# Decayed linear-memory attention layer with a top-two mixture of eight experts

A Trainium2 kernel in raw Bass, and a series of changes to it. Each change is traced through the code, then its result is given.

Stage one takes 16 chunks of 128 tokens from both batch rows through a software pipeline in which `step(n, par)` works on chunks n to n - 5 and loads chunk n + 1. Seven steps are peeled in front, `Fori` runs four trips of two steps, and steps 15 to 21 follow as plain code. Rows with token number and gates go to `sent_rows` by indirect DMA, and stage two runs 39 tiles of 256 rows through the experts and adds the results into `out` with accumulating indirect DMAs. Every engine has its own stream, and semaphore counts that grow by a fixed amount per chunk or tile order the accesses of both stages, including those between two instructions of one engine. Inside `Fori` the awaited counts are register values computed from the loop variable.

## The inputs

The reference program's inputs, by name, type and shape:

~~~text
L0_attn_out: float32 [2, 2048, 256]
L0_attn_W_write: float32 [256, 256]
L0_attn_W_read: float32 [256, 256]
L0_attn_decay: float32 [4]
L0_attn_log_alpha: float32 [4]
L0_ffn_gate_w: float32 [8, 256]
L0_ffn_w1: float32 [1024, 8, 256]
L0_ffn_b1: float32 [8, 1024]
L0_ffn_w2: float32 [256, 8, 1024]
L0_ffn_b2: float32 [8, 256]
~~~

## The kernel

This version passes the check below. Parts that the changes do not touch are left out, as marked.

~~~python
from contextlib import ExitStack
import numpy as np
import concourse.bass as bass
from concourse import mybir
F32 = mybir.dt.float32
F16 = mybir.dt.float16
BF16 = mybir.dt.bfloat16
I32 = mybir.dt.int32
U32 = mybir.dt.uint32
ALU = mybir.AluOpType
ACT = mybir.ActivationFunctionType
AX = mybir.AxisListType
P = 128
B, T, D = 2, 2048, 256
H, HD = 4, 64
E, F = 8, 1024
KD = D // P
MF = F // P
NCH = T // P
TOK = B * T
EPS = 1e-5
TILE = 256
CAP = TOK + TILE
NT = (2 * TOK + E * (TILE - 1)) // TILE
ROW = D + E + 1
WSCALE = 64.0
PIECE = 1024
NPIECE = E * 4
EW = 4 * 2 * PIECE
LAG = 5
PEEL1 = LAG + 2
CONST = {}
# ... lines 33 to 38 left out
NCONST = _at
# ... lines 40 to 43 left out
    def put(name, value):
        a, w = CONST[name]
        c[:, a:a + w] = value
# ... lines 47 to 60 left out
def build(nc, x, w_write, w_read, decay, log_alpha, gate_w, experts, b1, b2, const, out):
    with ExitStack() as ctx:
        def sb(name, shape, dt=F32):
            return ctx.enter_context(nc.sbuf_tensor(name, shape, dt))
        def sem(name):
            return ctx.enter_context(nc.semaphore(name))
        sent = nc.dram_tensor("sent_rows", (E * CAP + TILE, ROW), F32, kind="Internal").ap()
# ... lines 68 to 70 left out
        def const_of(name, rows=P):
            a, w = CONST[name]
            return consts[0:rows, a:a + w]
# ... lines 74 to 101 left out
        ARENA = 16128
        arena = sb("arena", [P, ARENA])
        at = [0]
        def carve(words):
            a = at[0]
            at[0] += words
            assert at[0] <= ARENA, at[0]
            return arena[:, a:a + words]
# ... lines 110 to 142 left out
        def small(w, dt=F32):
            a = small_at[0]
            small_at[0] += w
            v = tiny[:, a:a + w]
            return v if dt == F32 else v.bitcast(dt)
# ... lines 148 to 166 left out
        psum = ctx.enter_context(nc.psum_tensor("psum", [P, 8, 512], F32))
        ps_xT = psum[:, 0, :].rearrange("p (b k t) -> p b k t", b=2, k=KD)
        ps_mT = psum[:, 1, :].rearrange("p (b k t) -> p b k t", b=2, k=KD)
        ps_rank = psum[:, 0, 0:B * E].rearrange("p (b e) -> p b e", b=B)
        ps_total = psum[:, 0, B * E:B * E + E]
        ps_logit = psum[:, 1, 0:B * E].rearrange("p (b e) -> p b e", b=B)
        ps_val = psum[:, 2, :].rearrange("p (b d) -> p b d", b=2)
# ... lines 174 to 179 left out
        ps_y = psum[:, 4:8, 0:D].rearrange("p (s c) d -> p s c d", s=2)
        const_in = sem("const_in")
        setup_act = sem("setup_act")
        setup_dve = sem("setup_dve")
        setup_pool = sem("setup_pool")
        x_in = [sem(f"x_in{s}") for s in range(2)]
        w_in = sem("w_in")
        row_out = [sem(f"row_out{s}") for s in range(2)]
        x1_out = [sem(f"x1_out{s}") for s in range(2)]
        zrow_out = sem("zrow_out")
        S = {n: sem(n) for n in (
            "stats1_done", "moments1_done", "ve1_done", "rs1_done", "xn_done", "xT_ps", "xT_done", "xcol_done",
            "res_done", "keys_done", "queries_done", "val_ps", "val_done", "score_ps", "score_done",
            "read_ps", "read_done", "readcol_done", "state_ps", "state_done", "faded_done", "proj_ps",
            "x1_done", "stats2_done", "moments2_done", "ve2_done", "rs2_done", "xm_done", "hi_done", "lo_done",
            "mT_ps", "mT_done", "logit_ps", "logit_done", "top_done", "top_at_done", "shifted_done", "exp_done",
            "pick_done", "mask_done", "esum_done", "rsum_done", "masked_done", "rank_ps", "slots_done",
            "picked_done", "slot_i_done", "base_done", "gates_done", "token_done", "whi_done", "wlo_done")}
        carrier = [sem("carrier_dve"), sem("carrier_pool")]
        table_done = sem("table_done")
        table_step = sem("table_step")
        pad_out = sem("pad_out")
        b2_in = sem("b2_in")
        tile_ld = [sem(f"tile_ld{s}") for s in range(2)]
        S2 = {n: sem(n) for n in ("tileT_ps", "tileT_done", "prep_done", "wcur_done", "h_ps", "act_done",
                                  "hhi_done", "split_done", "l2_done", "ybias_done", "yout_done")}
        added = sem("added")
        block = ctx.enter_context(nc.Block())
        def is_int(n):
            return isinstance(n, int)
        def active(n, lag):
            return not is_int(n) or 0 <= n - lag < NCH
        def reached(eng, name, n):
            if not is_int(n) or n >= 0:
                eng.wait_ge(S[name], n + 1)
        def plainly(eng, *waits):
            for s, v in waits:
                if not is_int(v) or v > 0:
                    eng.wait_ge(s, v)
            if any(not is_int(v) for s, v in waits):
                eng.sem_inc(carrier[eng is nc.gpsimd], 1)
        def loaded(eng, slot_sem, n, par, each=16):
            if not is_int(n) or n >= 0:
                eng.wait_ge(slot_sem, (n - par) * (each // 2) + each)
        def stage_one(eng, step):
            for n in range(PEEL1):
                step(n, n % 2)
            trips = (NCH - 1 - PEEL1) // 2
            with eng.Fori(0, trips) as j:
                step(2 * j + PEEL1, PEEL1 % 2)
                step(2 * j + PEEL1 + 1, (PEEL1 + 1) % 2)
            for n in range(PEEL1 + 2 * trips, NCH + LAG + 1):
                step(n, n % 2)
        def stored(eng):
            for s in range(2):
                eng.wait_ge(x1_out[s], 16 * NCH // 2)
            eng.wait_ge(zrow_out, 16)
        def res_of(n):
            a = (n % 4) * (B * D)
            v = res[:, a:a + B * D] if is_int(a) else res[:, bass.ds(a, B * D)]
            return v.rearrange("p (b d) -> p b d", b=B)
        def both(rows, n):
            v = rows[0:B * T, :].rearrange("(b t) d -> t b d", b=B)
            return v[n * P:(n + 1) * P] if is_int(n) else v[bass.ds(n * P, P)]
        def stage_two(eng, step):
            step(-1, 1)
            step(0, 0)
            step(1, 1)
            trips = (NT - 4) // 2
            with eng.Fori(0, trips) as j:
                step(2 * j + 2, 0)
                step(2 * j + 3, 1)
            for i in range(2 + 2 * trips, NT + 1):
                step(i, i % 2)
        def has(i):
            return not is_int(i) or 0 <= i < NT
        def came(eng, name, i, per=1, k=None):
            if not is_int(i) or i >= 0:
                eng.wait_ge(S2[name], i * per + (per if k is None else k + 1))
        @block.sync
        def _(sp):
# ... lines 261 to 273 left out
            def load_x(n, par):
                reached(sp, "res_done", n - 2)
                reached(sp, "xn_done", n - 2)
                sp.dma_start(xt[:, par], both(x_rows, n)).then_inc(x_in[par], 16)
            load_x(0, 0)
            def step(n, par):
                if active(n + 1, 0):
                    load_x(n + 1, 1 - par)
                if active(n, 0):
                    reached(sp, "whi_done", n - 1)
                    reached(sp, "wlo_done", n - 1)
                    src = experts[2 * n:2 * n + 2] if is_int(n) else experts[bass.ds(2 * n, 2)]
                    sp.dma_start(staged, src.rearrange("a p w -> p a w")).then_inc(w_in, 16)
                if active(n, 3):
                    m = n - 3
                    reached(sp, "x1_done", m)
                    if active(n, 1):
                        reached(sp, "res_done", m + 2)
                    sp.dma_start(both(out, m), res_of(m)).then_inc(x1_out[1 - par], 16)
            stage_one(sp, step)
            sp.wait_ge(setup_pool, 3)
            sp.dma_start(out[TOK:TOK + TILE, :].rearrange("(p c) d -> p (c d)", c=2), zrow).then_inc(zrow_out, 16)
            sp.wait_ge(setup_dve, 12)
            sp.dma_start(sent[E * CAP:E * CAP + TILE, :].rearrange("(p c) w -> p (c w)", c=2),
                         pad[:].rearrange("p c w -> p (c w)")).then_inc(pad_out, 16)
            sp.wait_ge(table_done, 1)
            for s in range(2):
                sp.wait_ge(row_out[s], 64 * NCH // 2)
            reached(sp, "gates_done", NCH - 1)
            stored(sp)
            sp.dma_start(b2_all, b2.rearrange("(a e) d -> a (e d)", a=1).to_broadcast([P, E * D])).then_inc(b2_in, 16)
# ... lines 305 to 309 left out
            def load_tile(i, par):
                came(sp, "tileT_ps", i - 2)
                came(sp, "prep_done", i - 2)
                at_i = tile_row_i[0:1, i:i + 1] if is_int(i) else tile_row_i[0:1, bass.ds(i, 1)]
                r = sp.value_load(at_i, min_val=0, max_val=E * CAP)
                sp.dma_start(tile_in[:, par].rearrange("p c w -> p (c w)"),
                             sent[bass.ds(r, TILE), :].rearrange("(p c) w -> p (c w)", c=2)).then_inc(tile_ld[par], 16)
            def step2(i, par):
                if has(i + 2):
                    load_tile(i + 2, par)
            load_tile(0, 0)
            stage_two(sp, step2)
        @block.gpsimd
        def _(pool):
            pool.memset(minus_half[:], -0.5).then_inc(setup_pool, 1)
            pool.memset(zcol[:], 0.0)
            pool.memset(state[:], 0.0)
            pool.memset(readsT[:, 0, :, :, 0:1], 0.0).then_inc(setup_pool, 1)
            pool.memset(zrow, 0.0).then_inc(setup_pool, 1)
            pool.wait_ge(setup_pool, 1)
            def step(n, par):
                if active(n, 2):
                    m = n - 2
                    reached(pool, "xcol_done", m)
                    reached(pool, "xT_done", m)
                    if is_int(m) and m == 0:
                        pool.wait_ge(setup_act, 8)
                    reached(pool, "read_ps", m - 1)
                    for b in range(B):
                        last = pool.tensor_tensor(queries[:, b], xnT[:, par, b, :, 1:P + 1], decayQ[:], ALU.mult)
                    last.then_inc(S["queries_done"], 1)
                for lag, moments, ve, rs, got, mid, end, used in (
                        (0, moments1, ve1, rs1, "moments1_done", "ve1_done", "rs1_done", "xn_done"),
                        (3, moments2, ve2, rs2, "moments2_done", "ve2_done", "rs2_done", "xm_done")):
                    if active(n, lag):
                        m = n - lag
                        plainly(pool, (S[got], m + 1))
                        pool.tensor_scalar(ve, moments[:, :, 1], EPS, None, ALU.add).then_inc(S[mid], 1)
                        reached(pool, mid, m)
                        reached(pool, used, m - 1)
                        pool.tensor_tensor(rs, ve, minus_half[:].to_broadcast([P, B]), ALU.pow).then_inc(S[end], 1)
                if active(n, 2):
                    m = n - 2
                    reached(pool, "state_done", m - 1)
                    for b in range(B):
                        last = pool.tensor_tensor(faded[:, b], state[:, b],
                                                  decayC[:].unsqueeze(2).to_broadcast([P, KD, P]), ALU.mult)
                    last.then_inc(S["faded_done"], 1)
                if active(n, 0):
                    reached(pool, "xn_done", n)
                    loaded(pool, x_in[par], n, par)
                    loaded(pool, x1_out[par], n - 4, par)
                    pool.tensor_tensor(res_of(n), xt[:, par], xn[:, par], ALU.add).then_inc(S["res_done"], 1)
                if active(n, 1):
                    m = n - 1
# ... lines 365 to 371 left out
                if active(n, 4):
                    m = n - 4
                    reached(pool, "hi_done", m)
                    words = row[:, par, :, 0:D].bitcast(F16)
                    pool.tensor_tensor(words[:, :, D:2 * D], xm[:, par], words[:, :, 0:D],
                                       ALU.subtract).then_inc(S["lo_done"], 1)
                if active(n, 5):
                    m, mp = n - 5, 1 - par
                    if is_int(m) and m == 0:
                        pool.wait_ge(setup_dve, 12)
                    src = token_i[:, 2 * m:2 * m + 2] if is_int(m) else token_i[:, bass.ds(2 * m, 2)]
                    pool.tensor_copy(row[:, mp, :, ROW - 1].bitcast(I32), src).then_inc(S["token_done"], 1)
                    plainly(pool, *((S[name], m + 1) for name in
                                    ("token_done", "lo_done", "hi_done", "gates_done", "slot_i_done")))
                    for b in range(B):
                        for k in range(2):
                            at_bk = slot_i[:, 2 * b + k:2 * b + k + 1]
                            pool.indirect_dma_start(
                                out=sent, out_offset=bass.IndirectOffsetOnAxis(ap=at_bk, axis=0),
                                in_=row[:, mp, b, :], in_offset=None).then_inc(row_out[mp], 16)
            stage_one(pool, step)
            stored(pool)
            def step2(i, par):
                if has(i - 1):
                    for c in range(2):
                        plainly(pool, (S2["yout_done"], (i - 1) * 2 + c + 1), (added, (i - 1) * 32 + c * 16))
                        pool.indirect_dma_start(
                            out=out, out_offset=bass.IndirectOffsetOnAxis(ap=tok_cur[:, 1 - par, c:c + 1], axis=0),
                            in_=yout[:, 1 - par, c], in_offset=None, compute_op=ALU.add).then_inc(added, 16)
            stage_two(pool, step2)
            pool.wait_ge(added, 32 * NT)
        @block.scalar
        def _(a):
            a.wait_ge(const_in, 16 * 11)
            a.activation(gam[:], rates[:], ACT.Exp, scale=-1.0).then_inc(setup_act, 1)
            a.wait_ge(setup_dve, 2)
            a.activation(lng[:], gam[:], ACT.Ln).then_inc(setup_act, 1)
            a.wait_ge(setup_act, 2)
# ... lines 410 to 419 left out
            def split_high(n, half):
                if half == 0:
                    a.wait_ge(w_in, 16 * n + 16)
                o = (2 * n + half) * (2 * PIECE)
                dst = weights[:, o:o + PIECE] if is_int(o) else weights[:, bass.ds(o, PIECE)]
                ins = a.activation(dst, staged[:, half], ACT.Copy, scale=WSCALE)
                if half:
                    ins.then_inc(S["whi_done"], 1)
            def step(n, par):
                if active(n, 1):
                    m = n - 1
                    reached(a, "xT_ps", m)
                    reached(a, "score_ps", m - 2)
                    reached(a, "val_ps", m - 2)
                    reached(a, "queries_done", m - 2)
                    a.activation(xnT[:, 1 - par, :, :, 0:P].rearrange("p b k t -> p (b k) t"),
                                 ps_xT.rearrange("p b k t -> p (b k) t"), ACT.Copy).then_inc(S["xT_done"], 1)
                if (active(n, 1) and n - 1 != 0) if is_int(n) else True:
                    a.activation(xnT[:, par, :, :, P:P + 1].rearrange("p b k t -> p (b k) t"),
                                 ps_xT[:, :, :, 0:1].rearrange("p b k t -> p (b k) t"),
                                 ACT.Copy).then_inc(S["xcol_done"], 1)
                if is_int(n) and n - 1 == NCH:
                    a.activation(xnT[:, par, :, :, P:P + 1].rearrange("p b k t -> p (b k) t"),
                                 zcol[:], ACT.Copy).then_inc(S["xcol_done"], 1)
                if active(n, 4):
                    m = n - 4
                    reached(a, "mT_ps", m)
                    reached(a, "logit_ps", m - 1)
                    a.activation(xmT.rearrange("p b k t -> p (b k t)"), ps_mT.rearrange("p b k t -> p (b k t)"),
                                 ACT.Copy).then_inc(S["mT_done"], 1)
                if active(n, 5):
                    m = n - 5
                    reached(a, "shifted_done", m)
                    a.activation(shifted, shifted, ACT.Exp).then_inc(S["exp_done"], 1)
                if active(n, 0):
                    split_high(n, 0)
                if active(n, 2):
                    m = n - 2
                    reached(a, "val_ps", m)
                    reached(a, "state_ps", m - 1)
                    reached(a, "read_ps", m - 1)
                    a.activation(vals, ps_val, ACT.Copy).then_inc(S["val_done"], 1)
                if active(n, 4):
                    m = n - 4
                    reached(a, "xm_done", m)
                    loaded(a, row_out[par], m - 2, par, 64)
                    a.activation(row[:, par, :, 0:D].bitcast(F16)[:, :, 0:D], xm[:, par],
                                 ACT.Copy).then_inc(S["hi_done"], 1)
                if active(n, 0):
                    split_high(n, 1)
                if active(n, 2):
                    m = n - 2
                    reached(a, "read_ps", m)
                    reached(a, "proj_ps", m - 1)
                    a.activation(readsT[:, par, :, :, 1:P + 1].rearrange("p b k t -> p (b k) t"),
                                 ps_read.rearrange("p b k t -> p (b k) t"), ACT.Copy).then_inc(S["read_done"], 1)
                    a.activation(readsT[:, 1 - par, :, :, 0:1].rearrange("p b k t -> p (b k) t"),
                                 ps_read[:, :, :, P - 1:P].rearrange("p b k t -> p (b k) t"),
                                 ACT.Copy).then_inc(S["readcol_done"], 1)
            stage_one(a, step)
            a.wait_ge(table_done, 1)
            def gelu(i, par, pair):
                s = pair % 2
                came(a, "h_ps", i, 4, pair)
                if pair == 0:
                    came(a, "prep_done", i)
                if pair >= 2:
                    came(a, "split_done", i, 4, pair - 2)
                else:
                    came(a, "split_done", i - 1, 4, pair + 2)
                for m in range(2):
                    mm = 2 * pair + m
                    last = a.activation(act[:, s, m * TILE:(m + 1) * TILE], ps_h[:, s, m], ACT.Gelu_apprx_tanh,
                                        scale=1.0 / WSCALE, bias=b1_cur[:, par, mm:mm + 1])
                last.then_inc(S2["act_done"], 1)
            def step2(i, par):
                if has(i):
                    gelu(i, par, 0)
                if has(i - 1):
                    for c in range(2):
                        came(a, "ybias_done", i - 1, 2, c)
                        a.activation(yout[:, 1 - par, c], yout[:, 1 - par, c], ACT.Copy,
                                     scale=gate_cur[:, 1 - par, c:c + 1]).then_inc(S2["yout_done"], 1)
                if has(i):
                    gelu(i, par, 1)
                if has(i + 1):
                    came(a, "tileT_ps", i + 1)
                    came(a, "h_ps", i - 1, 4, 3)
                    a.activation(tileT[:, 1 - par].rearrange("p k t -> p (k t)"),
                                 ps_tileT.rearrange("p k t -> p (k t)"), ACT.Copy).then_inc(S2["tileT_done"], 1)
                if has(i):
                    gelu(i, par, 2)
                    gelu(i, par, 3)
            stage_two(a, step2)
        @block.vector
        def _(v):
            v.wait_ge(setup_act, 1)
            v.tensor_scalar(gam[:], gam[:], 1.0, None, ALU.add).then_inc(setup_dve, 1)
            v.wait_ge(setup_dve, 1)
            v.reciprocal(gam[:], gam[:]).then_inc(setup_dve, 1)
            v.memset(ones16[:], 1.0).then_inc(setup_dve, 1)
            v.tensor_copy(base[:], const_of("region")).then_inc(setup_dve, 1)
            v.tensor_copy(token_i[:], const_of("token")).then_inc(setup_dve, 1)
            v.memset(pad[:], 0.0).then_inc(setup_dve, 1)
            v.wait_ge(setup_dve, 6)
            for c in range(2):
                a0 = CONST["padtoken"][0] + c
                v.tensor_copy(pad[:, c, ROW - 1:ROW].bitcast(I32), consts[:, a0:a0 + 1]).then_inc(setup_dve, 1)
            v.wait_ge(setup_act, 3)
            for side in range(2):
                for k in range(KD):
                    v.tensor_tensor(decayM[:, side, k, :], decayM[:, side, k, :], before, ALU.mult).then_inc(setup_dve, 1)
            v.wait_ge(setup_dve, 12)
            def split_low(n, half):
                if half == 0:
                    reached(v, "whi_done", n)
                    v.wait_ge(w_in, 16 * n + 16)
                o = (2 * n + half) * (2 * PIECE)
                hi = weights[:, o:o + PIECE] if is_int(o) else weights[:, bass.ds(o, PIECE)]
                lo = weights[:, o + PIECE:o + 2 * PIECE] if is_int(o) else weights[:, bass.ds(o + PIECE, PIECE)]
                ins = v.scalar_tensor_tensor(out=lo, in0=staged[:, half], scalar=WSCALE, in1=hi, op0=ALU.mult,
                                             op1=ALU.subtract)
                if half:
                    ins.then_inc(S["wlo_done"], 1)
            def step(n, par):
                if active(n, 5):
                    m = n - 5
                    plainly(v, (S["logit_done"], m + 1))
                    for b in range(B):
                        last = v.max(top[:, b], logit[:, b])
                    last.then_inc(S["top_done"], 1)
                if active(n, 0):
                    plainly(v, (x_in[par], (n - par) * 8 + 16))
                    for b in range(B):
                        last = v.bn_stats(stats1[:, b], xt[:, par, b])
                    last.then_inc(S["stats1_done"], 1)
                if active(n, 5):
                    reached(v, "top_done", m)
                    v.tensor_tensor(shifted, logit, top[:, :, 0:1].to_broadcast([P, B, E]),
                                    ALU.subtract).then_inc(S["shifted_done"], 1)
                    for b in range(B):
                        last = v.max_index(top_at[:, b], top[:, b], logit[:, b])
                    last.then_inc(S["top_at_done"], 1)
                if active(n, 0):
                    plainly(v, (S["stats1_done"], n + 1), (S["ve1_done"], n))
                    for b in range(B):
                        last = v.bn_aggr(moments1[:, b], stats1[:, b])
                    last.then_inc(S["moments1_done"], 1)
                if active(n, 5):
                    reached(v, "top_at_done", m)
                    v.tensor_tensor(pick[:], const_of("experts").unsqueeze(1).unsqueeze(1).to_broadcast([P, B, 2, E]),
                                    top_at[:, :, 0:2].unsqueeze(3).to_broadcast([P, B, 2, E]),
                                    ALU.is_equal).then_inc(S["pick_done"], 1)
                if active(n, 3):
                    m = n - 3
                    reached(v, "proj_ps", m)
                    reached(v, "res_done", m)
                    v.tensor_tensor(res_of(m), ps_proj, res_of(m), ALU.add).then_inc(S["x1_done"], 1)
                if active(n, 5):
                    m = n - 5
                    reached(v, "pick_done", m)
                    reached(v, "rank_ps", m - 1)
                    v.tensor_tensor(mask[:], pick[:, :, 0], pick[:, :, 1], ALU.add).then_inc(S["mask_done"], 1)
                if active(n, 3):
                    m = n - 3
                    plainly(v, (S["x1_done"], m + 1))
                    for b in range(B):
                        last = v.bn_stats(stats2[:, b], res_of(m)[:, b])
                    last.then_inc(S["stats2_done"], 1)
                if active(n, 0):
                    reached(v, "rs1_done", n)
                    reached(v, "xT_ps", n - 2)
                    reached(v, "keys_done", n - 2)
                    reached(v, "res_done", n - 2)
                    for b in range(B):
                        last = v.tensor_scalar(xn[:, par, b], xt[:, par, b], moments1[:, b, 0:1], rs1[:, b:b + 1],
                                               ALU.subtract, ALU.mult)
                    last.then_inc(S["xn_done"], 1)
                if active(n, 3):
                    m = n - 3
                    plainly(v, (S["stats2_done"], m + 1), (S["ve2_done"], m))
                    for b in range(B):
                        last = v.bn_aggr(moments2[:, b], stats2[:, b])
                    last.then_inc(S["moments2_done"], 1)
                if active(n, 2):
                    m = n - 2
                    reached(v, "score_ps", m)
                    reached(v, "read_ps", m - 1)
                    for b in range(B):
                        last = v.tensor_tensor(scores[:, b].rearrange("p s k t -> p s (k t)"), ps_score[:, :, b],
                                               decayM[:].rearrange("p s k t -> p s (k t)"), ALU.mult)
                    last.then_inc(S["score_done"], 1)
                if active(n, 0):
                    split_low(n, 0)
                if active(n, 3):
                    m = n - 3
                    reached(v, "rs2_done", m)
                    reached(v, "mT_ps", m - 2)
                    reached(v, "lo_done", m - 2)
                    for b in range(B):
                        last = v.tensor_scalar(xm[:, 1 - par, b], res_of(m)[:, b], moments2[:, b, 0:1],
                                               rs2[:, b:b + 1], ALU.subtract, ALU.mult)
                    last.then_inc(S["xm_done"], 1)
                if active(n, 5):
                    m, mp = n - 5, 1 - par
                    reached(v, "exp_done", m)
                    v.tensor_reduce(esum, shifted, AX.X, ALU.add).then_inc(S["esum_done"], 1)
                    reached(v, "mask_done", m)
                    v.tensor_tensor(masked, shifted, mask[:], ALU.mult).then_inc(S["masked_done"], 1)
                    reached(v, "rank_ps", m)
                    reached(v, "base_done", m - 1)
                    v.tensor_tensor(slots, ps_rank, base[:].unsqueeze(1).to_broadcast([P, B, E]),
                                    ALU.add).then_inc(S["slots_done"], 1)
                    reached(v, "esum_done", m)
                    v.reciprocal(rsum, esum).then_inc(S["rsum_done"], 1)
                    reached(v, "slots_done", m)
                    v.tensor_tensor(base[:], ps_total, base[:], ALU.add).then_inc(S["base_done"], 1)
                    v.tensor_tensor(picked[:], pick[:], slots.unsqueeze(2).to_broadcast([P, B, 2, E]),
                                    ALU.mult).then_inc(S["picked_done"], 1)
                    reached(v, "rsum_done", m)
                    reached(v, "masked_done", m)
                    reached(v, "lo_done", m)
                    v.tensor_tensor(row[:, mp, :, D:D + E], masked, rsum.unsqueeze(2).to_broadcast([P, B, E]),
                                    ALU.mult).then_inc(S["gates_done"], 1)
                    loaded(v, row_out[par], m - 1, par, 64)
                    reached(v, "picked_done", m)
                    with nc.allow_low_precision(reason="whole numbers below 2**24"):
                        v.tensor_reduce(slot_i, picked[:].rearrange("p b k e -> p (b k) e"), AX.X,
                                        ALU.add).then_inc(S["slot_i_done"], 1)
                if active(n, 2):
                    m = n - 2
# ... lines 651 to 653 left out
                    for side in range(2):
                        d = slice(side * HD, (side + 1) * HD)
                        last = v.tensor_tensor(state[d, :, :, d].rearrange("p b k i -> p (b k) i"),
                                               ps_state[d, :, :, d].rearrange("p b k i -> p (b k) i"),
                                               faded[d, :, :, d].rearrange("p b k i -> p (b k) i"), ALU.add)
                    last.then_inc(S["state_done"], 1)
                if active(n, 4):
                    m = n - 4
                    reached(v, "logit_ps", m)
                    reached(v, "top_at_done", m - 1)
                    v.tensor_copy(logit, ps_logit).then_inc(S["logit_done"], 1)
                if active(n, 0):
                    split_low(n, 1)
            stage_one(v, step)
            count = [0]
            def link(ins):
                count[0] += 1
                ins.then_inc(table_step, 1)
                v.wait_ge(table_step, count[0])
            cnt, tiles, ends = (tab[:, i * E:(i + 1) * E] for i in range(3))
            t_exp, t_end, t_off, t_row, t_cl, t_tmp = (tab[:, 3 * E + i * NT:3 * E + (i + 1) * NT] for i in range(6))
            J = TOK // TILE
            tileno = const_of("tile", 1)
            reached(v, "base_done", NCH - 1)
            v.tensor_copy(pad_row_i, base[0:1, :])
            link(v.tensor_tensor(cnt, base[0:1, :], const_of("region", 1), ALU.subtract))
            c3 = cmp[:, 0:E * J].rearrange("p (e j) -> p e j", e=E)
            link(v.tensor_tensor(c3, cnt.unsqueeze(2).to_broadcast([1, E, J]),
                                 const_of("step", 1).unsqueeze(1).to_broadcast([1, E, J]), ALU.is_gt))
            link(v.tensor_reduce(tiles, c3, AX.X, ALU.add))
            c4 = cmp[:, 0:E * E].rearrange("p (e j) -> p e j", e=E)
            link(v.tensor_tensor(c4, tiles.unsqueeze(1).to_broadcast([1, E, E]),
# ... lines 686 to 706 left out
            def split(i, pair):
                s = pair % 2
                came(v, "act_done", i, 4, pair)
                if pair >= 2:
                    came(v, "l2_done", i, 4, pair - 2)
                else:
                    came(v, "l2_done", i - 1, 4, pair + 2)
                hi = h_hi[:, s].rearrange("p m t -> p (m t)")
                v.tensor_copy(hi, act[:, s]).then_inc(S2["hhi_done"], 1)
                came(v, "hhi_done", i, 4, pair)
                v.tensor_tensor(h_lo[:, s].rearrange("p m t -> p (m t)"), act[:, s], hi,
                                ALU.subtract).then_inc(S2["split_done"], 1)
            def step2(i, par):
                if has(i + 1):
                    at_i = tile_exp_i[0:1, i + 1:i + 2] if is_int(i) else tile_exp_i[0:1, bass.ds(i + 1, 1)]
                    e = v.value_load(at_i, min_val=0, max_val=E - 1)
                def fetch(part):
                    w = 2 * PIECE
                    v.tensor_copy(wcur[:, 1 - par, part * w:(part + 1) * w],
                                  weights[:, bass.ds(e * EW + part * w, w)]).then_inc(S2["wcur_done"], 1)
                if has(i):
                    split(i, 0)
                if has(i - 1):
                    for c in range(2):
                        came(v, "l2_done", i - 1, 4)
                        if is_int(i) and i == 1:
                            v.wait_ge(b2_in, 16)
                        if not is_int(i) or i >= 3:
                            v.wait_ge(added, (i - 2) * 32)
                        v.scalar_tensor_tensor(out=yout[:, 1 - par, c], in0=ps_y[:, 1 - par, c], scalar=1.0 / WSCALE,
                                               in1=b2_cur[:, 1 - par], op0=ALU.mult,
                                               op1=ALU.add).then_inc(S2["ybias_done"], 1)
                for part in range(4):
                    if has(i + 1):
                        if part == 0:
                            came(v, "l2_done", i - 1, 4)
                        fetch(part)
                    if has(i) and part < 3:
                        split(i, part + 1)
                if has(i + 1):
                    v.wait_ge(tile_ld[1 - par], ((i + 1) - (1 - par)) * 8 + 16)
                    if is_int(i) and i == -1:
                        v.wait_ge(b2_in, 16)
                    came(v, "yout_done", i - 1, 2)
                    came(v, "ybias_done", i - 1, 2)
                    if not is_int(i) or i >= 1:
                        v.wait_ge(added, i * 32)
                    v.tensor_copy(b1_cur[:, 1 - par], b1T[:].rearrange("p e m -> p (e m)")[:, bass.ds(e * MF, MF)])
                    v.tensor_copy(b2_cur[:, 1 - par], b2_all[:, bass.ds(e * D, D)])
                    for c in range(2):
                        v.tensor_copy(gate_cur[:, 1 - par, c:c + 1], tile_in[:, 1 - par, c, bass.ds(e + D, 1)])
                    v.tensor_copy(tok_cur[:, 1 - par], tile_in[:, 1 - par, :, ROW - 1].bitcast(I32)).then_inc(
                        S2["prep_done"], 1)
            stage_two(v, step2)
        @block.tensor
        def _(pe):
            pe.wait_ge(const_in, 16 * 11)
            pe.wait_ge(setup_act, 8)
            pe.wait_ge(setup_dve, 12)
            pe.wait_ge(setup_pool, 2)
            def step(n, par):
                if active(n, 1):
# ... lines 769 to 822 left out
                if active(n, 5):
# ... lines 824 to 831 left out
                    pe.matmul(ps_total, ones16[:], mask[:, 0], start=True, stop=False)
                    pe.matmul(ps_total, ones16[:], mask[:, 1], start=False, stop=True).then_inc(S["rank_ps"], 1)
                if active(n, 2):
                    m = n - 2
# ... lines 836 to 860 left out
            def first(i, par, pair):
# ... lines 862 to 869 left out
                for mm in range(2):
                    m = 2 * pair + mm
                    n = 0
                    for k in range(KD):
                        for lo, part in ((0, k), (0, KD + k), (1, k)):
                            last = pe.matmul(ps_h[:, s, mm], w1_of(par, k, lo, m), tileT[:, par, part],
                                             start=(n == 0), stop=(n == 3 * KD - 1))
                            n += 1
                last.then_inc(S2["h_ps"], 1)
            def second(i, par, pair):
                s = pair % 2
# ... lines 881 to 883 left out
                for mm in range(2):
                    m = 2 * pair + mm
                    for c in range(2):
                        hh = h_hi[:, s, mm, c * P:(c + 1) * P]
                        hl = h_lo[:, s, mm, c * P:(c + 1) * P]
                        for n, (lhs, lo) in enumerate(((hh, 0), (hh, 1), (hl, 0))):
                            last = pe.matmul(ps_y[:, par, c], lhs, w2_of(par, m, lo), start=(m == 0 and n == 0),
                                             stop=(m == MF - 1 and n == 2))
                last.then_inc(S2["l2_done"], 1)
            def step2(i, par):
                if has(i):
                    first(i, par, 0)
                if has(i - 1):
                    second(i - 1, 1 - par, 3)
                if has(i):
                    first(i, par, 1)
                if has(i + 1):
                    pe.wait_ge(tile_ld[1 - par], ((i + 1) - (1 - par)) * 8 + 16)
                    came(pe, "tileT_done", i)
                    for part in range(4):
                        for c in range(2):
                            words = tile_in[:, 1 - par, c, 0:D].bitcast(F16)
                            last = pe.transpose(ps_tileT[:, part, c * P:(c + 1) * P],
                                                words[:, part * P:(part + 1) * P], ident16[:])
                    last.then_inc(S2["tileT_ps"], 1)
                if has(i):
                    second(i, par, 0)
                    first(i, par, 2)
                    second(i, par, 1)
                    first(i, par, 3)
                    second(i, par, 2)
            stage_two(pe, step2)
def kernel(L0_attn_out, L0_attn_W_write, L0_attn_W_read, L0_attn_decay, L0_attn_log_alpha,
# ... lines 917 to 936 left out
    args = [nc.dram_tensor(f"in_{n}", v.shape, mybir.dt.from_np(v.dtype), kind="ExternalInput").ap()
            for n, v in arrays.items()]
    out = nc.dram_tensor("out", (TOK + TILE, D), F32, kind="ExternalOutput").ap()
# ... lines 940 to 943 left out
~~~

## The check

Each version is built for the chip and then run in the instruction-level simulator with its race detector on. The run must end, and the outputs must be finite and agree with the reference within bounds. A version can fail by a data race (a PSUM bank conflict among them), a semaphore race, a deadlock, NaN or inf, wrong values, a read of memory that it has not written, or a refusal by the build. The simulator fills memory that was never written with NaN and refuses most reads of bytes that still belong to an earlier tile.

## Change 1, to the kernel above

This one passes the check and is taken as given; a later change starts from it.

~~~diff
--- before.py
+++ after.py
@@ -195,7 +195,6 @@
             "mT_ps", "mT_done", "logit_ps", "logit_done", "top_done", "top_at_done", "shifted_done", "exp_done",
             "pick_done", "mask_done", "esum_done", "rsum_done", "masked_done", "rank_ps", "slots_done",
             "picked_done", "slot_i_done", "base_done", "gates_done", "token_done", "whi_done", "wlo_done")}
-        carrier = [sem("carrier_dve"), sem("carrier_pool")]
         table_done = sem("table_done")
         table_step = sem("table_step")
         pad_out = sem("pad_out")
@@ -213,11 +212,11 @@
             if not is_int(n) or n >= 0:
                 eng.wait_ge(S[name], n + 1)
         def plainly(eng, *waits):
+            waits = [(s, v if is_int(v) else eng.snap(v)) for s, v in waits if not is_int(v) or v > 0]
+            if any(not is_int(v) for s, v in waits):
+                eng.wait_ge(setup_pool, 1)
             for s, v in waits:
-                if not is_int(v) or v > 0:
-                    eng.wait_ge(s, v)
-            if any(not is_int(v) for s, v in waits):
-                eng.sem_inc(carrier[eng is nc.gpsimd], 1)
+                eng.wait_ge(s, v)
         def loaded(eng, slot_sem, n, par, each=16):
             if not is_int(n) or n >= 0:
                 eng.wait_ge(slot_sem, (n - par) * (each // 2) + each)
~~~

## Change 2, on top of change 1

~~~diff
--- before.py
+++ after.py
@@ -380,8 +380,12 @@
                         pool.wait_ge(setup_dve, 12)
                     src = token_i[:, 2 * m:2 * m + 2] if is_int(m) else token_i[:, bass.ds(2 * m, 2)]
                     pool.tensor_copy(row[:, mp, :, ROW - 1].bitcast(I32), src).then_inc(S["token_done"], 1)
-                    plainly(pool, *((S[name], m + 1) for name in
-                                    ("token_done", "lo_done", "hi_done", "gates_done", "slot_i_done")))
+                    reached(pool, "token_done", m)
+                    reached(pool, "lo_done", m)
+                    reached(pool, "hi_done", m)
+                    reached(pool, "gates_done", m)
+                    reached(pool, "slot_i_done", m)
+                    pool.wait_ge(setup_pool, 1)
                     for b in range(B):
                         for k in range(2):
                             at_bk = slot_i[:, 2 * b + k:2 * b + k + 1]
@@ -393,7 +397,10 @@
             def step2(i, par):
                 if has(i - 1):
                     for c in range(2):
-                        plainly(pool, (S2["yout_done"], (i - 1) * 2 + c + 1), (added, (i - 1) * 32 + c * 16))
+                        came(pool, "yout_done", i - 1, 2, c)
+                        if not (is_int(i) and i == 1 and c == 0):
+                            pool.wait_ge(added, (i - 1) * 32 + c * 16)
+                        pool.wait_ge(setup_pool, 1)
                         pool.indirect_dma_start(
                             out=out, out_offset=bass.IndirectOffsetOnAxis(ap=tok_cur[:, 1 - par, c:c + 1], axis=0),
                             in_=yout[:, 1 - par, c], in_offset=None, compute_op=ALU.add).then_inc(added, 16)
~~~

The change replaces the two `plainly` calls ahead of the Pool engine's indirect DMAs with `reached`, `came` and a wait on `added`, each group closed by a constant wait on `setup_pool`. Two things are to be checked: whether the waits on `yout_done` and `added` reach the same counts in peeled and looped steps, and whether `indirect_dma_start` can follow register waits with only that constant wait between.

`came(pool, "yout_done", i - 1, 2, c)` waits for (i - 1) * 2 + c + 1. The Activation engine raises `yout_done` once per half tile, two per tile, so this is the half that the DMA reads. For `added`, 2(i - 1) + c accumulating DMAs come earlier at 16 each, which gives `(i - 1) * 32 + c * 16`. Peeled i = 1 with c = 0 would wait for 0; the new condition skips it, and the version it starts from dropped it by `v > 0`. In the loop, i = 2 to 35, both waits are always emitted. In stage one each `reached` gives m + 1, with m at least 0 under `active(n, 5)`. All counts are unchanged.

A DMA does not wait on semaphores itself; the issuing sequencer does so before dispatch. The register waits therefore hold the Pool stream, and the constant one follows. `pool.wait_ge(setup_pool, 1)` was passed once during setup, so it is met at once. `indirect_dma_start` is issued only after all of them, the wait on `token_done` for the Pool engine's own write into `row` included.

Verdict: it passes the check.

Result: the version passed the check.

## Change 3, to the kernel above

~~~diff
--- before.py
+++ after.py
@@ -343,7 +343,8 @@
                         (3, moments2, ve2, rs2, "moments2_done", "ve2_done", "rs2_done", "xm_done")):
                     if active(n, lag):
                         m = n - lag
-                        plainly(pool, (S[got], m + 1))
+                        pool.wait_ge(setup_pool, 1)
+                        reached(pool, got, m)
                         pool.tensor_scalar(ve, moments[:, :, 1], EPS, None, ALU.add).then_inc(S[mid], 1)
                         reached(pool, mid, m)
                         reached(pool, used, m - 1)
~~~

The change replaces the `plainly` call before the Pool engine's `tensor_scalar` that writes `ve` with a constant wait on `setup_pool` followed by `reached` on the moments semaphore. Two things are to be checked: whether that `tensor_scalar` can directly follow a register-valued wait with no `carrier` increment between, and whether `reached` waits for the same count of `moments1_done` and `moments2_done` in every step.

The new pair is `pool.wait_ge(setup_pool, 1)` and then `reached(pool, got, m)`. In the loop the second has a register count, and `pool.tensor_scalar` comes next. Two lines further down `reached(pool, used, m - 1)` also has a register count, and `pool.tensor_tensor(rs, ...)` follows it directly. A wait is handled by the sequencer alone, which passes on the next instruction only when the count is there, so no increment is needed in between. The constant wait is met at once: the Pool engine passed `pool.wait_ge(setup_pool, 1)` before its first step.

For lags 0 and 3, `active(n, lag)` keeps a peeled m in 0 to 15. `plainly` waited for m + 1, which is at least 1 and was never filtered out. `reached` emits a wait for every m >= 0 with the same m + 1. Vector raises `moments1_done` and `moments2_done` once per chunk, on the last of two `bn_aggr`, so m + 1 means that both batch rows of chunk m are in `moments`. In the loop the same expression is used, and the write of `ve` uses complete statistics in every step.

Verdict: it passes the check.

Result: the version passed the check.

## Change 4, on top of change 2

~~~diff
--- before.py
+++ after.py
@@ -211,12 +211,8 @@
         def reached(eng, name, n):
             if not is_int(n) or n >= 0:
                 eng.wait_ge(S[name], n + 1)
-        def plainly(eng, *waits):
-            waits = [(s, v if is_int(v) else eng.snap(v)) for s, v in waits if not is_int(v) or v > 0]
-            if any(not is_int(v) for s, v in waits):
-                eng.wait_ge(setup_pool, 1)
-            for s, v in waits:
-                eng.wait_ge(s, v)
+        def plain_wait(eng):
+            eng.wait_ge(setup_dve, 12)
         def loaded(eng, slot_sem, n, par, each=16):
             if not is_int(n) or n >= 0:
                 eng.wait_ge(slot_sem, (n - par) * (each // 2) + each)
@@ -342,7 +338,8 @@
                         (3, moments2, ve2, rs2, "moments2_done", "ve2_done", "rs2_done", "xm_done")):
                     if active(n, lag):
                         m = n - lag
-                        plainly(pool, (S[got], m + 1))
+                        pool.wait_ge(setup_pool, 1)
+                        reached(pool, got, m)
                         pool.tensor_scalar(ve, moments[:, :, 1], EPS, None, ALU.add).then_inc(S[mid], 1)
                         reached(pool, mid, m)
                         reached(pool, used, m - 1)
@@ -380,12 +377,12 @@
                         pool.wait_ge(setup_dve, 12)
                     src = token_i[:, 2 * m:2 * m + 2] if is_int(m) else token_i[:, bass.ds(2 * m, 2)]
                     pool.tensor_copy(row[:, mp, :, ROW - 1].bitcast(I32), src).then_inc(S["token_done"], 1)
+                    pool.wait_ge(setup_pool, 1)
                     reached(pool, "token_done", m)
                     reached(pool, "lo_done", m)
                     reached(pool, "hi_done", m)
                     reached(pool, "gates_done", m)
                     reached(pool, "slot_i_done", m)
-                    pool.wait_ge(setup_pool, 1)
                     for b in range(B):
                         for k in range(2):
                             at_bk = slot_i[:, 2 * b + k:2 * b + k + 1]
@@ -397,10 +394,10 @@
             def step2(i, par):
                 if has(i - 1):
                     for c in range(2):
+                        pool.wait_ge(setup_pool, 1)
                         came(pool, "yout_done", i - 1, 2, c)
                         if not (is_int(i) and i == 1 and c == 0):
                             pool.wait_ge(added, (i - 1) * 32 + c * 16)
-                        pool.wait_ge(setup_pool, 1)
                         pool.indirect_dma_start(
                             out=out, out_offset=bass.IndirectOffsetOnAxis(ap=tok_cur[:, 1 - par, c:c + 1], axis=0),
                             in_=yout[:, 1 - par, c], in_offset=None, compute_op=ALU.add).then_inc(added, 16)
@@ -550,12 +547,14 @@
             def step(n, par):
                 if active(n, 5):
                     m = n - 5
-                    plainly(v, (S["logit_done"], m + 1))
+                    plain_wait(v)
+                    reached(v, "logit_done", m)
                     for b in range(B):
                         last = v.max(top[:, b], logit[:, b])
                     last.then_inc(S["top_done"], 1)
                 if active(n, 0):
-                    plainly(v, (x_in[par], (n - par) * 8 + 16))
+                    plain_wait(v)
+                    loaded(v, x_in[par], n, par)
                     for b in range(B):
                         last = v.bn_stats(stats1[:, b], xt[:, par, b])
                     last.then_inc(S["stats1_done"], 1)
@@ -567,7 +566,9 @@
                         last = v.max_index(top_at[:, b], top[:, b], logit[:, b])
                     last.then_inc(S["top_at_done"], 1)
                 if active(n, 0):
-                    plainly(v, (S["stats1_done"], n + 1), (S["ve1_done"], n))
+                    plain_wait(v)
+                    reached(v, "stats1_done", n)
+                    reached(v, "ve1_done", n - 1)
                     for b in range(B):
                         last = v.bn_aggr(moments1[:, b], stats1[:, b])
                     last.then_inc(S["moments1_done"], 1)
@@ -588,7 +589,8 @@
                     v.tensor_tensor(mask[:], pick[:, :, 0], pick[:, :, 1], ALU.add).then_inc(S["mask_done"], 1)
                 if active(n, 3):
                     m = n - 3
-                    plainly(v, (S["x1_done"], m + 1))
+                    plain_wait(v)
+                    reached(v, "x1_done", m)
                     for b in range(B):
                         last = v.bn_stats(stats2[:, b], res_of(m)[:, b])
                     last.then_inc(S["stats2_done"], 1)
@@ -603,7 +605,9 @@
                     last.then_inc(S["xn_done"], 1)
                 if active(n, 3):
                     m = n - 3
-                    plainly(v, (S["stats2_done"], m + 1), (S["ve2_done"], m))
+                    plain_wait(v)
+                    reached(v, "stats2_done", m)
+                    reached(v, "ve2_done", m - 1)
                     for b in range(B):
                         last = v.bn_aggr(moments2[:, b], stats2[:, b])
                     last.then_inc(S["moments2_done"], 1)
@@ -630,7 +634,6 @@
                     m, mp = n - 5, 1 - par
                     reached(v, "exp_done", m)
                     v.tensor_reduce(esum, shifted, AX.X, ALU.add).then_inc(S["esum_done"], 1)
-                    reached(v, "mask_done", m)
                     v.tensor_tensor(masked, shifted, mask[:], ALU.mult).then_inc(S["masked_done"], 1)
                     reached(v, "rank_ps", m)
                     reached(v, "base_done", m - 1)
@@ -638,8 +641,8 @@
                                     ALU.add).then_inc(S["slots_done"], 1)
                     reached(v, "esum_done", m)
                     v.reciprocal(rsum, esum).then_inc(S["rsum_done"], 1)
+                    v.tensor_tensor(base[:], ps_total, base[:], ALU.add).then_inc(S["base_done"], 1)
                     reached(v, "slots_done", m)
-                    v.tensor_tensor(base[:], ps_total, base[:], ALU.add).then_inc(S["base_done"], 1)
                     v.tensor_tensor(picked[:], pick[:], slots.unsqueeze(2).to_broadcast([P, B, 2, E]),
                                     ALU.mult).then_inc(S["picked_done"], 1)
                     reached(v, "rsum_done", m)
~~~

The change replaces `plainly` by constant waits ahead of register waits, drops the wait on `mask_done` before `masked`, and moves the `base` update ahead of the wait on `slots_done`. Two things are to be checked: whether the instructions behind those register waits can directly follow them, and whether the accesses to `mask` and `base` stay ordered in every step, the last ones included.

`plain_wait(v)` asks for 12 of the 12 increments of `setup_dve`, passed before stage one. The register waits behind it are sequencer work, and `reached` and `loaded` give the old counts, so the instructions behind them stay ordered.

`mask` is written before the second `bn_stats` group. Up to n = 18 the wait on `stats2_done` orders that write before `masked`. At n = 19 and 20 `active(n, 3)` is false, and only `exp_done` lies between, which the Activation engine raises after `shifted_done`, older than the write. That read is unordered.

`base` breaks first, at n = 5, where `active(n, 5)` first holds. Vector issues `esum`, `masked`, then `slots`, which reads `base`. The next wait is `esum_done` at 1; it covers Vector's work up to the `esum` reduction and nothing behind it. After `v.reciprocal(rsum, esum)` comes the write `v.tensor_tensor(base[:], ps_total, base[:], ALU.add)`, with `reached(v, "slots_done", m)` behind it. No count places the read by `slots` before this write. On a chip the FIFO queue starts it behind `slots` and the reciprocal; the check's rule is broken: a data race on `base`.

Verdict: it fails with a data race.

Result: the version failed with a data race.

~~~text
RaceCondition: Single-core race (core 0)
WRITE(base) without proper synchronization with prior op READ(base) which is DVE instruction #105, but this WRITE is only synchronized with DVE instructions through #103.
Prior Instruction I-1922 : DVE TensorTensor wait:S[rank_ps]>=1 out=[dt.float32@tiny_set+128:[[176, 128], [1, 16]]] in=[dt.float32@psum_set:[[4096, 128], [1, 16]], dt.float32@base_set:[[8, 128], [0, 2], [1, 8]]] op=AluOpType.add  update:S[slots_done]++1
Current Instruction I-1925 : DVE TensorTensor out=[dt.float32@base_set:[[8, 128], [1, 8]]] in=[dt.float32@psum_set+16:[[4096, 128], [1, 8]], dt.float32@base_set:[[8, 128], [1, 8]]] op=AluOpType.add  update:S[base_done]++1
~~~

## Change 5, to the kernel above

~~~diff
--- before.py
+++ after.py
@@ -624,7 +624,6 @@
                     m, mp = n - 5, 1 - par
                     reached(v, "exp_done", m)
                     v.tensor_reduce(esum, shifted, AX.X, ALU.add).then_inc(S["esum_done"], 1)
-                    reached(v, "mask_done", m)
                     v.tensor_tensor(masked, shifted, mask[:], ALU.mult).then_inc(S["masked_done"], 1)
                     reached(v, "rank_ps", m)
                     reached(v, "base_done", m - 1)
@@ -632,8 +631,8 @@
                                     ALU.add).then_inc(S["slots_done"], 1)
                     reached(v, "esum_done", m)
                     v.reciprocal(rsum, esum).then_inc(S["rsum_done"], 1)
+                    v.tensor_tensor(base[:], ps_total, base[:], ALU.add).then_inc(S["base_done"], 1)
                     reached(v, "slots_done", m)
-                    v.tensor_tensor(base[:], ps_total, base[:], ALU.add).then_inc(S["base_done"], 1)
                     v.tensor_tensor(picked[:], pick[:], slots.unsqueeze(2).to_broadcast([P, B, 2, E]),
                                     ALU.mult).then_inc(S["picked_done"], 1)
                     reached(v, "rsum_done", m)
~~~

The change drops the wait on `mask_done` before the product into `masked`, and moves the update of `base` ahead of the wait on `slots_done`. Two things are to be checked: whether the write of `mask` is complete before `masked` reads it in every step, the last ones included, and whether the read of `base` for `slots` is ordered before the write that updates `base`.

`mask` is written by Vector after `reached(v, "pick_done", m)` and read for `masked` later in the same step. From n = 5 to 18 the second `bn_aggr` group stands between, behind a wait on `stats2_done`, raised by a `bn_stats` queued after the write of `mask`. At n = 19 and 20 chunk n - 3 does not exist. Only `exp_done` is left, which follows `shifted_done`, raised before `mask` is written. There the read is unordered, a first fault.

At n = 5, fourteen steps earlier, `slots` reads `base` after a wait on `rank_ps`; the wait on `base_done` is not emitted at m = 0. The one wait between that read and the update of `base` is `reached(v, "esum_done", m)`, and `esum` was issued two instructions before `slots`, so its count says nothing of `slots`. The update of `base` now follows the reciprocal, ahead of `reached(v, "slots_done", m)`.

So `base` is overwritten with no count for its reader, and this race is met first. The Trainium skill's page "VectorE: DVE Perf Modes" reports that one intervening instruction removed the stale reads after a write that it measured; here a write follows a read, with the reciprocal between: the check's rule is broken, not a measured hazard.

Verdict: it fails with a data race.

Result: the version failed with a data race.

~~~text
RaceCondition: Single-core race (core 0)
WRITE(base) without proper synchronization with prior op READ(base) which is DVE instruction #105, but this WRITE is only synchronized with DVE instructions through #103.
Prior Instruction I-1869 : DVE TensorTensor wait:S[rank_ps]>=1 out=[dt.float32@tiny_set+128:[[176, 128], [1, 16]]] in=[dt.float32@psum_set:[[4096, 128], [1, 16]], dt.float32@base_set:[[8, 128], [0, 2], [1, 8]]] op=AluOpType.add  update:S[slots_done]++1
Current Instruction I-1872 : DVE TensorTensor out=[dt.float32@base_set:[[8, 128], [1, 8]]] in=[dt.float32@psum_set+16:[[4096, 128], [1, 8]], dt.float32@base_set:[[8, 128], [1, 8]]] op=AluOpType.add  update:S[base_done]++1
~~~
